# A change to a kernel

A Trainium2 kernel in raw Bass for eight cores. Each change is traced through the code before it is run; then its result is given, and at the end why.

## The inputs

The reference program's inputs, by name, type and shape, before any split over the cores:

~~~text
L0_attn_x: float32 [16, 256, 128]
L0_attn_w_q: float32 [128, 1024]
L0_attn_w_k: float32 [128, 1024]
L0_attn_w_v: float32 [128, 2048]
L0_attn_w_a: float32 [128, 16]
L0_attn_w_b: float32 [128, 16]
L0_attn_w_g: float32 [128, 2048]
L0_attn_w_out: float32 [2048, 128]
L0_attn_A_log: float32 [16]
L0_attn_dt_bias: float32 [16]
L0_attn_conv_q: float32 [1024, 4]
L0_attn_conv_k: float32 [1024, 4]
L0_attn_conv_v: float32 [2048, 4]
L0_attn_norm_w: float32 [128]
L0_ffn_gate_w: float32 [8, 128]
L0_ffn_wg: float32 [8, 128, 176]
L0_ffn_wu: float32 [8, 128, 176]
L0_ffn_wd: float32 [8, 176, 128]
L0_ffn_swg: float32 [128, 352]
L0_ffn_swu: float32 [128, 352]
L0_ffn_swd: float32 [352, 128]
~~~

## The kernel

This version passes the check below. Parts that the changes do not touch are left out, as marked.

~~~python
from contextlib import ExitStack
import concourse.bass as bass
from concourse import mybir
F32 = mybir.dt.float32
I32 = mybir.dt.int32
BF16 = mybir.dt.bfloat16
ALU = mybir.AluOpType
ACT = mybir.ActivationFunctionType
AX_X = mybir.AxisListType.X
CORES = 8
P = 128
HEADS = 16
DK = 64
DV = 128
TAPS = 4
SEQS = 2
PARTS = 2
TILES = SEQS * PARTS
SEQ = PARTS * P
TOKS = SEQS * SEQ
HALF_TOKS = SEQS * P
UNITS = 4
UH = HEADS // UNITS
PAIRS = UH * TILES
SUB = 32
SUBS = P // SUB
HALF = P // 2
EXPERTS = 8
INTER = 176
# ... lines 30 to 38 stand in the diff
Q_SCALE = DK ** -0.5
NO_DECAY = -(2.0 ** 15)
C_ID, C_LE, C_GT, C_IND = 0, P, 2 * P, 3 * P
C_END = C_IND + SUB
ORDER = {
    "sync": """
        sub_out.0 sub_out.1 sub_in.0 sub_out.2 sub_out.3 sub_done.0 sub_in.1 blocks.0 blocks.1 sub_done.1
        blocks.2 blocks.3 experts_in store.0 store.1""",
    "tensor": """
        open>0 proj.0.0>1 ab>2 proj.0.1>3 proj.0.2>4 proj.0.3>5 proj.1.0>6 vproj.0.0>7 proj.1.1>0 vproj.0.1>2
        proj.1.2>1 vproj.0.2>3 proj.1.3>4 vproj.0.3>5 proj.2.0>6 proj.2.1>7 proj.2.2>0 norms.0>1 proj.2.3>2
        normsT.0>4 proj.3.0>1 decay.0.0>6 proj.3.1>4 decay.0.1>3 decay.0.2>6 decay.0.3>3 norms.1>7 decay.1.0>6
# ... lines 51 to 71 left out
    "scalar": """
# ... lines 73 to 82 left out
        vsilu.2.0 vsilu.2.1 W64.2.1 Y32.3 vt.2.0 vt.2.1 vt.2.2 TY.3 vt.2.3 turn.1.1 Y64.3.0 vproj.3.0 y.2.0
        vproj.3.1 Y64.3.1 vproj.3.2 state.2 vproj.3.3 vsilu.3.0 o.2.0 squares.2.0 vsilu.3.1 WY.3 y.2.1 vt.3.0
        W64.3.0 vt.3.1 o.2.1 y.3.0 squares.2.1 W64.3.1 vt.3.2 state.3 vt.3.3 o.3.0 gate.3.0 squares.3.0 gate.3.1
        turn.2.0 gate.3.2 turn.2.1 gate.3.3 y.3.1 o.3.1 turn.3.0 squares.3.1 hT.0 up.0.0.0 logits.0 up.0.0.1
        turn.3.1 up.0.0.2 up.0.1.0 up.0.1.1 up.0.1.2 up.0.2.0 up.0.2.1 up.0.2.2 up.0.3.0 hT.1 up.0.3.1 up.0.3.2
        logits.1 up.0.4.0 up.0.4.1 up.0.4.2 up.1.0.0 up.1.0.1 up.1.0.2 up.1.1.0 up.1.1.1 up.1.1.2 up.1.2.0
        up.1.2.1 up.1.2.2 up.1.3.0 up.1.3.1 up.1.3.2 up.1.4.0 up.1.4.1 up.1.4.2""",
    "vector": """
        open ab conv.0.0 conv.0.1 log_decays.0 conv.0.2 log_decays.1 conv.0.3 log_decays.2 conv.1.0 log_decays.3
# ... lines 92 to 143 stand in the diff
    for word in ORDER[engine].split():
        name, *at = word.split(">")[0].split(".")
        out.append((name, *map(int, at)))
    return out
def banks_of():
    return [[int(b) for b in word.split(">")[1]] for word in ORDER["tensor"].split()]
def fills_of(step):
    what, *at = step
    by_parity = {"kk": 1, "qk": 1, "y": 1, "o": 1, "turn": 1, "ks": 0, "qs": 0}
    if what == "open":
# ... lines 154 to 159 left out
def build_layer(nc, x, w_q, w_k, w_v, w_a, w_b, w_g, w_out, A_log, dt_bias, conv_q, conv_k, conv_v,
# ... lines 161 to 164 left out
    place, bank_of, before, held = {}, {}, {}, {}
# ... lines 166 to 173 left out
    with ExitStack() as ctx:
        def sb(name, shape, dt=F32):
            return ctx.enter_context(nc.sbuf_tensor(name, shape, dt))
        def sem(name):
            return ctx.enter_context(nc.semaphore(name))
# ... lines 179 to 201 left out
        xin = sb("xin", [P, TILES, P])
        xn = sb("xn", [P, TILES, P])
# ... lines 204 to 215 left out
        ktok = [t[:, :, :].rearrange("p m (h d) -> p m h d", h=2) for t in (xn, sb("ktok", [P, 4, P]))]
# ... lines 217 to 227 left out
        hT = xT
        wexp = sb("wexp", [P, TILES, EXPERTS])
        sub_in = nc.dram_tensor("sub_in", (UNITS, PAIRS, SUBS, SUB, SUB), F32, kind="Internal").ap()
        sub_out = nc.dram_tensor("sub_out", (2, UNITS, PAIRS, SUBS, SUB, SUB), F32, kind="Internal").ap()
        def rows(name, n=HEADS):
            return sb(name, [P, TILES, n])[:, :, :]
        early = state[:, 0].rearrange("p m d -> p (m d)")
        ab_arg, ab_exp = (early[:, i * TILES * 2 * HEADS:(i + 1) * TILES * 2 * HEADS].rearrange("p (c n) -> p c n", c=TILES) for i in range(2))
# ... lines 236 to 248 stand in the diff
        def bank(*key):
            return banks[bank_of[key]]
        filled = {k: sem(f"{k}_filled") for k in kinds}
        read = {k: sem(f"{k}_read") for k in kinds}
        def await_fill(eng, *key):
            eng.wait_ge(filled[key[0]], place[key])
        def await_read(eng, *key):
            eng.wait_ge(read[key[0]], place[key])
        x_in, ab_in, small_in, con_in, qk0_in, qk_in, v0_in, gate_in, o_in, route_in = (
            sem(n) for n in ("x_in", "ab_in", "small_in", "con_in", "qk0_in", "qk_in", "v0_in", "gate_in",
                             "o_in", "route_in"))
        up_in, down_in = sem("up_in"), sem("down_in")
        decay_row_ready, x_normed, ab_args, ab_exps, g_ready = (
            sem(n) for n in ("decay_row_ready", "x_normed", "ab_args", "ab_exps", "g_ready"))
        proj_tap, vproj_tap, gm_ready, bars_ready, conv_done, vconv_done = (
            sem(n) for n in ("proj_tap", "vproj_tap", "gm_ready", "bars_ready", "conv_done", "vconv_done"))
        k_silu, q_silu, k_squares, q_squares, v_silu = (
            sem(n) for n in ("k_silu", "q_silu", "k_squares", "q_squares", "v_silu"))
        m_ready, r_ready, sub_stored, sub_loaded, inv_solved, inv_stored = (
            sem(n) for n in ("m_ready", "r_ready", "sub_stored", "sub_loaded", "inv_solved", "inv_stored"))
        blocks_in, right_in = ([sem(f"{n}{i}") for i in range(2)] for n in ("blocks_in", "right_in"))
        t_zeroed, kscaled, gamma_negated, o_squared, gated, w_o_scaled, units_set, neg_b_ready, weighed = (
            sem(n) for n in ("t_zeroed", "kscaled", "gamma_negated", "o_squared", "gated", "w_o_scaled", "units_set", "neg_b_ready", "weighed"))
# ... lines 272 to 278 stand in the diff
            return v.unsqueeze(3).broadcast_to([P, v.shape[1], v.shape[2], n])
        def by_pair(v):
            return v.rearrange("p (s k) t -> p s k t", s=SEQS)
        def flat(v):
            return v.rearrange("p m t -> p (m t)")
        def by_seq(v):
            return v.rearrange("p (s t) -> p s t", s=SEQS)
        def of_part(t, part):
            return t[:, SEQS * part:SEQS * (part + 1)]
        def tok_cols(part, seq):
            return slice(SEQ * seq + P * part, SEQ * seq + P * (part + 1))
# ... lines 290 to 294 left out
        with nc.Block() as block:
            @block.sync
            def _(sp):
                sp.dma_start(xin[:, 0::SEQS, :], x[0].rearrange("(c p) d -> p c d", p=P)).then_inc(x_in, 16)
# ... lines 299 to 307 left out
                sp.dma_start(taps_v[:, :, :], conv_v.rearrange("(j p) w -> p j w", p=P)).then_inc(v0_in, 16)
# ... lines 309 to 313 left out
                def sub_out_step(u):
                    await_read(sp, "kk", u, 1, 1)
# ... lines 316 to 318 left out
                def sub_in_step(pair):
                    sp.wait_ge(sub_stored, 16 * SUBS * 2 * (pair + 1))
                    sp.dma_start(sub_n[pair], sub_in[2 * pair:2 * pair + 2].rearrange("u g b s t -> (u g b) s t")).then_inc(sub_loaded, 16)
                def sub_done_step(pair):
                    for m, t in ((0, sub_w[pair]), (1, sub_t[pair])):
                        sp.wait_ge(inv_solved, 2 * pair + m + 1)
                        sp.dma_start(sub_out[m, 2 * pair:2 * pair + 2].rearrange("u g b s t -> (u g b) s t"), t).then_inc(inv_stored, 16)
# ... lines 326 to 335 left out
                def experts_in():
# ... lines 337 to 339 left out
                    await_fill(sp, "vproj", UNITS - 1, 3)
                    sp.dma_start(w_up2[:, 0:EXPERTS * INTER].rearrange("p (e i) -> p e i", e=EXPERTS), wu.rearrange("e h i -> h e i")).then_inc(up_in, 16)
                    sp.dma_start(w_up2[:, EXPERTS * INTER:], swu).then_inc(up_in, 16)
                    await_fill(sp, "gate", UNITS - 1, TILES - 1)
# ... lines 344 to 350 left out
                def store(h):
                    await_read(sp, "down", h, EXPERTS // 2, 1)
                    sp.dma_start(out.rearrange("s (c p) d -> p c s d", p=P)[:, h], xin[:, SEQS * h:SEQS * (h + 1), :]).then_inc(stored, 16)
                mine = {"experts_in": experts_in, "store": store, "sub_out": sub_out_step, "sub_in": sub_in_step, "sub_done": sub_done_step, "blocks": blocks_step}
# ... lines 355 to 359 left out
            def _(pe):
# ... lines 361 to 363 left out
                def claim(*key):
                    if key in before:
                        await_read(pe, *before[key])
                def open_step():
                    pe.wait_ge(warm_up_set, 1)
                    zeros = flat(y64[:, 0:P // HALF, :])
                    for _ in range(WARM_UPS):
                        mm(bank("xT")[:, 0:P], zeros, zeros)
                    pe.wait_ge(con_in, 16)
                    for c in range(TILES):
                        pe.wait_ge(x_normed, c + 1)
                        last = T.transpose(bank("xT")[:, tok_cols(c // SEQS, c % SEQS)], xn[:, c, :], ident)
                    last.then_inc(filled["xT"], 1)
                def ab_():
                    claim("ab")
                    pe.wait_ge(ab_in, 32)
                    await_read(pe, "xT")
                    for c in range(TILES):
                        last = mm(bank("ab")[:, 2 * HEADS * c:2 * HEADS * (c + 1)], xT[:, tok_cols(c // SEQS, c % SEQS)], w_ab[:, :])
                    last.then_inc(filled["ab"], 1)
                def gam():
                    claim("gam")
                    pe.wait_ge(g_ready, 1)
                    mm(bank("gam")[:, 0:SEQS * HEADS], le_mask, g_tok[:, SEQS:, :]).then_inc(filled["gam"], 1)
                def proj(u, i):
                    claim("proj", u, i)
                    pe.wait_ge(*((qk0_in, 64) if u == 0 else (qk_in, 32)))
                    await_read(pe, "xT")
                    at = (HEADS * DK if i < 2 else 0) + UH * DK * u + P * (i % 2)
                    mm(bank("proj", u, i)[:, :], w_qk[:, at:at + P], xT[:, :]).then_inc(filled["proj"], 1)
                def decay(u, g):
# ... lines 395 to 399 left out
                    mm(bank("decay", u, g)[:, :], ident16, bars16[:, :].unsqueeze(1).broadcast_to([P, 4, P]),
                       start=False).then_inc(filled["decay"], 1)
                def norms(u):
# ... lines 403 to 406 left out
                    last.then_inc(filled["norms"], 1)
                def normsT(u):
                    claim("normsT", u)
                    await_read(pe, "norms", u)
                    for c in range(TILES):
                        last = T.transpose(bank("normsT", u)[:, P * c:P * (c + 1)], squares_of(u)[:, 0, tok_cols(c // SEQS, c % SEQS)], ident)
                    last.then_inc(filled["normsT"], 1)
# ... lines 414 to 423 left out
                def kk(u, part):
                    pe.wait_ge(k_silu, u + 1)
                    both_parities(("kk", u, part), u, part, lambda par, seq, k2, m: (head_T(u, k2, par, part, seq),) * 2)
                def qk(u, part):
# ... lines 428 to 435 left out
                def vt(u, g):
# ... lines 437 to 441 left out
                    last.then_inc(filled["vt"], 1)
                def gate(u, c):
                    claim("gate", u, c)
                    pe.wait_ge(gate_in, 16)
                    mm(bank("gate", u, c)[:, :], xT[:, tok_cols(c // SEQS, c % SEQS)],
                       w_gate[:, UH * DV * u:UH * DV * (u + 1)]).then_inc(filled["gate"], 1)
# ... lines 448 to 455 left out
                def TY(u):
                    claim("TY", u)
                    pe.wait_ge(blocks_in[u % 2], 16 * 5 * (u // 2 + 1))
                    await_read(pe, "Y32", u)
# ... lines 460 to 463 left out
                def WY(u):
                    claim("WY", u)
                    pe.wait_ge(blocks_in[u % 2], 16 * 5 * (u // 2 + 1))
                    await_read(pe, "Y32", u)
# ... lines 468 to 473 left out
                def Y64(u, h):
                    claim("Y64", u, h)
                    await_read(pe, "TY", u)
# ... lines 477 to 480 left out
                def W64(u, h):
                    claim("W64", u, h)
                    await_read(pe, "Y64", u, h)
                    await_read(pe, "WY", u)
# ... lines 485 to 487 left out
                def ktok_(u):
# ... lines 489 to 491 left out
                    last.then_inc(filled["ktok"], 1)
                def y(u, part):
                    await_read(pe, "W64", u, part)
                    for par in range(2):
# ... lines 496 to 499 left out
                        else:
                            await_read(pe, "ks", u, par)
# ... lines 502 to 533 left out
                def attn(u, part):
                    claim("attn", u, part)
                    pe.wait_ge(w_o_scaled, 1)
                    await_read(pe, "turn", u, part, 1)
# ... lines 538 to 541 left out
                    last.then_inc(filled["attn"], 1)
                def hidden_T(h):
# ... lines 544 to 547 left out
                    for seq in range(SEQS):
                        pe.wait_ge(h_normed, SEQS * h + seq + 1)
                        last = T.transpose(bank("hT", h)[:, P * seq:P * (seq + 1)], xn[:, SEQS * h + seq, :], ident)
                    last.then_inc(filled["hT"], 1)
                def logits(h):
                    claim("logits", h)
                    pe.wait_ge(route_in, 16)
                    await_read(pe, "hT", h)
# ... lines 556 to 558 left out
                    last.then_inc(filled["logits"], 1)
                def up(h, i, j):
                    pe.wait_ge(up_in, 64)
                    await_read(pe, "hT", h)
# ... lines 563 to 577 left out
                    last.then_inc(filled["up"], 1)
                def down(h, i):
                    pe.wait_ge(down_in, 16 * 6)
                    pe.wait_ge(down_zeroed, 1)
                    await_read(pe, "up", h, i, 2)
# ... lines 583 to 586 left out
                    for seq in range(SEQS):
# ... lines 588 to 595 left out
                        for e in range(2):
                            r = slice(HALF * e, HALF * (e + 1))
                            last = mm(bank("down", h, i, e)[:, t], z[r, 2, t], w_down[r, n, 2, :], start=False)
                            if seq == SEQS - 1:
                                last.then_inc(filled["down"], 1)
                    if i == 0:
                        last.then_inc(filled["down"], 1)
                mine = {"open": open_step, "ab": ab_, "gam": gam, "proj": proj, "decay": decay, "norms": norms, "normsT": normsT, "kk": kk, "qk": qk, "vproj": vproj,
# ... lines 604 to 610 left out
            def _(act):
                A = nc.scalar
                act.dma_start(xin[:, 1::SEQS, :], x[1].rearrange("(c p) d -> p c d", p=P)).then_inc(x_in, 16)
# ... lines 614 to 619 left out
                def open_step():
                    await_fill(act, "xT")
                    A.activation(xT[:, :], bank("xT")[:, :], ACT.Copy).then_inc(read["xT"], 1)
# ... lines 623 to 625 left out
                def gam():
                    await_fill(act, "gam")
                    A.activation(gamma.rearrange("p s h -> p (s h)"), bank("gam")[:, 0:SEQS * HEADS], ACT.Exp).then_inc(read["gam"], 1)
# ... lines 629 to 635 left out
                def decay_exp(u, g):
                    await_fill(act, "decay", u, g)
                    A.activation(flat(eb[:, u, g]), bank("decay", u, g)[:, :], ACT.Exp).then_inc(read["decay"], 1)
                def copy_norms(u):
                    await_fill(act, "norms", u)
                    A.activation(squares_of(u)[:, 0, :], bank("norms", u)[:, :], ACT.Copy).then_inc(read["norms"], 1)
# ... lines 642 to 647 left out
                def newest_taps_v(u, i):
# ... lines 649 to 651 left out
                    A.activation(vT[:, i, :], bank("vproj", u, i)[:, :], ACT.Copy,
                                 scale=taps_v[:, UH * u + i, TAPS - 1:TAPS]).then_inc(vproj_tap, 1)
# ... lines 654 to 657 left out
                def copy_v(u, g):
                    await_fill(act, "vt", u, g)
                    A.activation(flat(vr[:, u % 2, g]), bank("vt", u, g)[:, :], ACT.Copy).then_inc(read["vt"], 1)
# ... lines 661 to 704 left out
                def squares(u, part):
                    for par in range(2):
                        g = 2 * part + par
                        if part:
                            await_read(act, "qs", u, par)
                        else:
                            await_read(act, "o", u, 0, par)
# ... lines 712 to 724 left out
                def route_exp(h):
                    await_read(act, "logits", h)
                    A.activation(of_part(rt[1], h), of_part(rt[0], h), ACT.Exp).then_inc(route_exps, 1)
                def silu_up(h, i, j):
                    m = place["up", h, i, j] - 1
                    rows_ = min(P, SHARED - P * j) if i == 0 else P
                    await_fill(act, "up", h, i, j)
                    if m >= 4:
                        act.wait_ge(read["up"], m - 3)
                    A.activation(silu_of[0:rows_, m % 4, :], bank("up", h, i, j)[0:rows_, 0:HALF_TOKS], ACT.Silu).then_inc(up_silu, 1)
                mine = {"open": open_step, "ab": ab_, "gam": gam, "proj": newest_taps_qk, "decay": decay_exp,
# ... lines 736 to 743 left out
            def _(dve):
                V = nc.vector
                steps = [0]
                def link(ins):
                    steps[0] += 1
                    ins.then_inc(dve_step, 1)
                    dve.wait_ge(dve_step, steps[0])
                chain = {}
                def chain_wait(name):
                    if name in chain:
                        dve.wait_ge(dve_step, chain[name])
                def chain_mark(name, ins):
# ... lines 756 to 774 stand in the diff
                    steps[0] += TILES
                    dve.wait_ge(dve_step, steps[0])
                    for c in range(TILES):
# ... lines 778 to 786 stand in the diff
                    return v.unsqueeze(1).broadcast_to([P, TILES, HEADS])
                def open_step():
                    for e in range(EXPERTS):
                        V.memset(rank_row[:, e:e + 1], float(EXPERTS - e))
                    dve.wait_ge(x_in, 16 * SEQS)
                    layernorm()
                def decay_args():
                    dve.wait_ge(decay_row_ready, 1)
                    link(V.tensor_scalar(decay_row[:, :], decay_row[:, :], -1.0, None, ALU.mult))
                    await_fill(dve, "ab")
                    ab = bank("ab")[:, 0:TILES * 2 * HEADS].rearrange("p (c n) -> p c n", c=TILES)
                    link(V.tensor_tensor(lin, ab[:, :, 0:HEADS], every_tile(dt_row[:, :]), ALU.add))
                    V.tensor_copy(ab_arg[:, :, HEADS:], ab[:, :, HEADS:]).then_inc(read["ab"], 1)
                    V.scalar_tensor_tensor(out=ab_arg[:, :, 0:HEADS], in0=lin, scalar=-1.0, in1=lin, op0=ALU.mult,
                                           op1=ALU.max).then_inc(ab_args, 1)
                def log_decays(k):
# ... lines 803 to 805 left out
                    chain_wait("log_decays")
                    def series(n):
                        return lambda: V.scalar_tensor_tensor(out=t3, in0=t3, scalar=1.0 / n, in1=t2, op0=ALU.add, op1=ALU.mult)
                    ins = [
# ... lines 810 to 822 left out
                    if k == 15:
                        ins.then_inc(g_ready, 1)
                    else:
                        chain_mark("log_decays", ins)
                def conv(what, u, i, dst, t, tap_done):
# ... lines 828 to 830 left out
                    for d in range(2, TAPS):
                        ins = V.scalar_tensor_tensor(out=dst[:, :, d:], in0=src[:, :, 0:SEQ - d], scalar=t[:, TAPS - 1 - d:TAPS - d],
# ... lines 833 to 835 left out
                    ins.then_inc(read[what], 1)
                def conv_qk(u, i):
                    conv("proj", u, i, qkT[:, u, i, :], (taps_k if i < 2 else taps_q)[:, 2 * u + i % 2, :], proj_tap)
                def conv_v(u, i):
                    conv("vproj", u, i, vT[:, i, :], taps_v[:, UH * u + i, :], vproj_tap)
                def of_unit(t, u):
                    return t[:, :, UH * u:UH * (u + 1)]
                def norms(u):
                    await_fill(dve, "normsT", u)
                    z = z_qk[:, u]
                    V.tensor_scalar(z.rearrange("p c (i h) -> p c i h", h=2),
# ... lines 847 to 853 stand in the diff
                    V.scalar_tensor_tensor(out=of_unit(neg_b, u), in0=rk, scalar=-1.0, in1=of_unit(beta_tok, u),
                                           op0=ALU.mult, op1=ALU.mult).then_inc(neg_b_ready, 1)
                def kk(u, part):
                    for par in range(2):
                        g = 2 * part + par
# ... lines 859 to 875 stand in the diff
                def solve(pair, j, k):
                    rows_, cols = j + 1, SUB - 1 - j
                    n, w = sub_n[pair], sub_w[pair]
                    prod = sub_t[pair].rearrange("p a b -> p (a b)")[:, 0:rows_ * cols].rearrange("p (a b) -> p a b", a=rows_)
                    if j == 0 and k == 0:
                        dve.wait_ge(units_set, 2 * pair + 2)
                        dve.wait_ge(sub_loaded, 16 * (pair + 1))
                    chain_wait(f"solve{pair}")
                    if k == 0:
                        chain_mark(f"solve{pair}", V.tensor_tensor(prod, w[:, 0:rows_, j].unsqueeze(2).broadcast_to([P, rows_, cols]),
                                                                   n[:, j, j + 1:].unsqueeze(1).broadcast_to([P, rows_, cols]), ALU.mult))
                        return
                    ins = V.tensor_tensor(w[:, 0:rows_, j + 1:], w[:, 0:rows_, j + 1:], prod, ALU.add)
                    if j < SUB - 2:
                        chain_mark(f"solve{pair}", ins)
                    else:
                        ins.then_inc(inv_solved, 1)
                def sub_done(pair):
                    dve.wait_ge(inv_solved, 2 * pair + 1)
                    V.tensor_copy(sub_t[pair], sub_w[pair].rearrange("p a b -> p b a")).then_inc(inv_solved, 1)
                def qk(u, part):
# ... lines 897 to 902 left out
                    for par in range(2):
                        e = flat(eb[:, u, 2 * part + par])
                        await_fill(dve, "qk", u, part, par)
                        V.scalar_tensor_tensor(out=e, in0=bank("qk", u, part, par)[:, :], scalar=-1.0, in1=e, op0=ALU.mult,
                                               op1=ALU.mult).then_inc(read["qk"], 1)
                def ktok_use(u):
                    dve.wait_ge(kscaled, 2 * u + 2)
                    await_fill(dve, "ktok", u)
                    V.tensor_tensor(ktok[u % 2].rearrange("p m h d -> p (m h) d"),
                                    bank("ktok", u)[:, :].rearrange("p (n d) -> p n d", d=DK),
                                    kscale[:, u].rearrange("p s h -> p (s h)").unsqueeze(2).broadcast_to([P, 2 * UH, DK]),
                                    ALU.mult).then_inc(read["ktok"], 1)
                def from_state(what, u, t):
                    for par in range(2):
# ... lines 917 to 921 left out
                        else:
                            await_read(dve, "o", u, 1, par)
# ... lines 924 to 929 left out
                def sums(u, part):
                    dve.wait_ge(o_squared, 2 * u + part + 1)
                    dve.wait_ge(q_floor, u + 1)
                    V.scalar_tensor_tensor(out=of_part(o_z[:, u], part), in0=of_part(o_ssq[:, u], part), scalar=1.0 / DV,
                                           in1=of_part(z_qk[:, u, :, UH:], part), op0=ALU.mult, op1=ALU.add).then_inc(o_z_ready, 1)
                def gating(u, part):
                    for par in range(2):
                        g = 2 * part + par
                        await_read(dve, "gate", u, SEQS * part + 1)
                        dve.wait_ge(o_fac_ready, 2 * u + part + 1)
                        for m, (seq, k2) in enumerate(pairs_of):
                            h = 2 * k2 + par
                            v = vr[:, u % 2, g, m, :]
                            last = V.scalar_tensor_tensor(out=v, in0=v, scalar=o_fac[:, u, SEQS * part + seq, h:h + 1],
                                                          in1=sgate[:, u % 2, g, m, :], op0=ALU.mult, op1=ALU.mult)
                        last.then_inc(gated, 1)
                def attn(u, part):
                    await_fill(dve, "attn", u, part)
                    if u:
                        await_read(dve, "attn", u - 1, part)
                    to = flat(of_part(xin, part))
# ... lines 951 to 958 stand in the diff
                            ins = V.bn_stats(stats[:, c, :], xin[:, c, :])
                    elif k == 1:
# ... lines 961 to 972 stand in the diff
                    return v.unsqueeze(2).broadcast_to([P, SEQS, EXPERTS])
                def logits(h, k):
                    top = of_part(rtmax, h)
                    scores = bank("logits", h)[:, 0:SEQS * EXPERTS].rearrange("p (c e) -> p c e", c=SEQS)
                    if k == 0:
                        await_fill(dve, "logits", h)
                        chain_mark("route", V.tensor_reduce(out=top, in_=scores, axis=AX_X, op=ALU.max))
                    else:
                        chain_wait("route")
                        V.tensor_tensor(of_part(rt[0], h), scores, over_experts(top), ALU.subtract).then_inc(read["logits"], 1)
                def route(h, k):
# ... lines 984 to 988 left out
                    chain_wait("route")
# ... lines 990 to 1004 left out
                def up(h, i, j):
                    m = place["up", h, i, j] - 1
                    rows_ = min(P, SHARED - P * j) if i == 0 else P
                    await_fill(dve, "up", h, i, j)
                    dve.wait_ge(up_silu, m + 1)
                    if i >= 2:
                        await_fill(dve, "down", h, i - 2, min(i - 2, 1))
                    V.tensor_tensor(z_of[0:rows_, h, i % 2, j, :], bank("up", h, i, j)[0:rows_, HALF_TOKS:], silu_of[0:rows_, m % 4, :],
                                    ALU.mult).then_inc(read["up"], 1)
                def down(h, i):
                    if i == 0:
                        await_fill(dve, "down", h, i, 0)
                        to = flat(of_part(xin, h))
                        V.tensor_tensor(to, bank("down", h, i, 0)[:, 0:HALF_TOKS], to, ALU.add).then_inc(read["down"], 1)
                        return
                    chain_wait("route")
                    for e in range(2):
                        await_fill(dve, "down", h, i, e)
                        dve.wait_ge(read["down"], place["down", h, i, e] - 1)
                        for seq in range(SEQS):
                            c = SEQS * h + seq
                            n = 2 * (i - 1) + e
# ... lines 1027 to 1033 stand in the diff
                        "gating": gating, "attn": attn, "hnorm": hidden_norm, "logits": logits, "route": route, "up": up, "down": down}
                for what, *at in steps_of("vector"):
                    if what in mine:
                        mine[what](*at)
            @block.gpsimd
# ... lines 1039 to 1050 stand in the diff
                    G.memset(sub_w[pair], 0.0).then_inc(units_set, 1)
                    pool.wait_ge(units_set, 2 * pair + 1)
                    G.memset(sub_w[pair].rearrange("p a b -> p (a b)")[:, 0:area:SUB + 1], 1.0).then_inc(units_set, 1)
                def gam():
                    await_read(pool, "gam")
                    G.tensor_scalar(neg_gamma, gamma, -1.0, None, ALU.mult).then_inc(gamma_negated, 1)
                def experts_in():
                    await_fill(pool, "gate", UNITS - 1, TILES - 1)
                    pool.wait_ge(r_ready, 4 * UNITS)
                    for lo in (0, HALF):
                        last = G.memset(w_down[lo:lo + HALF - REST, 0:EXPERTS // 2, 2, :], 0.0)
                    last.then_inc(down_zeroed, 1)
                def gm_step(u, g):
# ... lines 1064 to 1066 left out
                    if n > 2:
                        pool.wait_ge(filled["decay"], n - 2)
# ... lines 1069 to 1071 left out
                def add_tap(dst, buffer, done):
                    dst, src = by_seq(dst), by_seq(buffer)
                    G.tensor_tensor(dst[:, :, 1:], dst[:, :, 1:], src[:, :, 0:SEQ - 1], ALU.add).then_inc(done, 1)
                def conv_add(u, i):
                    await_read(pool, "proj", u, i)
                    add_tap(qkT[:, u, i, :], squares_of(u)[:, i, :], conv_done)
                def vconv_add(u, i):
                    await_read(pool, "vproj", u, i)
                    add_tap(vT[:, i, :], flat(vr[:, u % 2, i]), vconv_done)
                def weigh(u, g):
                    pool.wait_ge(neg_b_ready, u + 1)
                    await_read(pool, "decay", u, g)
                    e = by_pair(eb[:, u, g])
                    G.tensor_tensor(e, e, over_cols(at_unit(neg_b, u, g // 2, g % 2), P), ALU.mult).then_inc(weighed, 1)
                def lengthen(u, g):
                    part, par = g // 2, g % 2
                    await_read(pool, "vt", u, g)
# ... lines 1089 to 1100 stand in the diff
def layout_constants():
    import numpy as np
    i = np.arange(P)[:, None]
    j = np.arange(P)[None, :]
    parts = [i == j, i <= j, i > j, i // HALF == np.arange(SUB)[None, :]]
    return np.ascontiguousarray(np.concatenate(parts, axis=1).astype(np.float32))
_INS = ["L0_attn_x", "L0_attn_w_q", "L0_attn_w_k", "L0_attn_w_v", "L0_attn_w_a", "L0_attn_w_b", "L0_attn_w_g",
        "L0_attn_w_out", "L0_attn_A_log", "L0_attn_dt_bias", "L0_attn_conv_q", "L0_attn_conv_k", "L0_attn_conv_v",
# ... lines 1109 to 1132 left out
~~~

## The check

Each version is built for the chip and then run in the instruction-level simulator with its race detector on. The run must end, and the outputs must be finite and agree with the reference within bounds. A version can fail by a data race, a semaphore race, a deadlock, NaN or inf, wrong values, a read of memory that it has not written, or a refusal by the build. The simulator fills memory that was never written with NaN and refuses most reads of bytes that still belong to an earlier tile.

## Change 1, to the kernel above

~~~diff
--- before.py
+++ after.py
@@ -30,9 +30,7 @@
 REST = INTER - P
 SHARED = 2 * INTER
 HID = EXPERTS * INTER + SHARED
-RSQRT_STEPS = 11
 WARM_UPS = 16
-RSQRT_MAGIC = float(0x5F3759DF)
 LN_EPS = 1e-5
 L2_EPS = 1e-6
 RMS_EPS = 1e-5
@@ -92,52 +90,49 @@
         vconv.0.0 log_decays.4 w_o log_decays.5 conv.1.1 log_decays.6 log_decays.7 log_decays.8 log_decays.9
         log_decays.10 log_decays.11 log_decays.12 conv.1.2 log_decays.13 vconv.0.1 log_decays.14 conv.1.3
         log_decays.15 log_decays.16 log_decays.17 log_decays.18 conv.2.0 normsT.0 vconv.0.2 conv.2.1 conv.2.2
-        conv.2.3 normsT.1 conv.3.0 factor.0.0 conv.3.1 kk.0.0 conv.3.2 kk.0.1 vconv.0.3 kk.1.0 factor.0.1 factor.0.2
-        factor.0.3 kk.1.1 factor.0.4 qk.0.0 factor.0.5 ktok.0 factor.0.6 factor.0.7 factor.0.8 qk.0.1 conv.3.3
-        factor.0.9 factor.0.10 factor.0.11 solve.0.0.0 solve.0.0.1 solve.0.1.0 solve.0.1.1 solve.0.2.0 solve.0.2.1
-        solve.0.3.0 solve.0.3.1 solve.0.4.0 solve.0.4.1 solve.0.5.0 solve.0.5.1 solve.0.6.0 solve.0.6.1 solve.0.7.0
-        solve.0.7.1 solve.0.8.0 solve.0.8.1 solve.0.9.0 solve.0.9.1 solve.0.10.0 solve.0.10.1 solve.0.11.0
-        solve.0.11.1 solve.0.12.0 solve.0.12.1 solve.0.13.0 solve.0.13.1 solve.0.14.0 solve.0.14.1 solve.0.15.0
-        solve.0.15.1 solve.0.16.0 solve.0.16.1 solve.0.17.0 solve.0.17.1 solve.0.18.0 solve.0.18.1 solve.0.19.0
-        normsT.2 solve.0.19.1 solve.0.20.0 solve.0.20.1 solve.0.21.0 solve.0.21.1 solve.0.22.0 solve.0.22.1 kk.2.0
-        solve.0.23.0 solve.0.23.1 kk.2.1 solve.0.24.0 solve.0.24.1 solve.0.25.0 normsT.3 solve.0.25.1 factor.1.0
-        solve.0.26.0 factor.1.1 solve.0.26.1 factor.1.2 solve.0.27.0 factor.1.3 solve.0.27.1 vconv.1.0 solve.0.28.0
-        kk.3.0 solve.0.28.1 factor.1.4 solve.0.29.0 vconv.1.1 solve.0.29.1 factor.1.5 solve.0.30.0 kk.3.1
-        solve.0.30.1 vconv.1.2 sub_done.0 qk.1.0 vconv.1.3 qk.1.1 ktok.1 qk.2.0 solve.1.0.0 factor.1.6 solve.1.0.1
-        factor.1.7 solve.1.1.0 factor.1.8 solve.1.1.1 qk.2.1 solve.1.2.0 factor.1.9 solve.1.2.1 factor.1.10
-        solve.1.3.0 qk.3.0 solve.1.3.1 solve.1.4.0 factor.1.11 solve.1.4.1 solve.1.5.0 solve.1.5.1 solve.1.6.0
-        solve.1.6.1 solve.1.7.0 solve.1.7.1 solve.1.8.0 solve.1.8.1 solve.1.9.0 solve.1.9.1 solve.1.10.0
-        solve.1.10.1 solve.1.11.0 solve.1.11.1 solve.1.12.0 solve.1.12.1 solve.1.13.0 solve.1.13.1 solve.1.14.0
-        solve.1.14.1 solve.1.15.0 solve.1.15.1 solve.1.16.0 solve.1.16.1 solve.1.17.0 solve.1.17.1 solve.1.18.0
-        solve.1.18.1 solve.1.19.0 solve.1.19.1 solve.1.20.0 solve.1.20.1 solve.1.21.0 solve.1.21.1 solve.1.22.0
-        solve.1.22.1 solve.1.23.0 qk.3.1 solve.1.23.1 solve.1.24.0 solve.1.24.1 solve.1.25.0 solve.1.25.1
-        solve.1.26.0 solve.1.26.1 solve.1.27.0 solve.1.27.1 solve.1.28.0 solve.1.28.1 solve.1.29.0 ks.0 ktok.2
-        solve.1.29.1 sums.0.0 solve.1.30.0 solve.1.30.1 sub_done.1 gating.0.0 qs.0 ks.1 sums.0.1 attn.0.0 gating.0.1
-        sums.1.0 qs.1 vconv.2.0 attn.0.1 gating.1.0 sums.1.1 vconv.2.1 vconv.2.2 vconv.2.3 attn.1.0 gating.1.1
-        ktok.3 vconv.3.0 vconv.3.1 vconv.3.2 vconv.3.3 ks.2 attn.1.1 sums.2.0 gating.2.0 qs.2 sums.2.1 gating.2.1
-        ks.3 sums.3.0 attn.2.0 gating.3.0 attn.2.1 qs.3 attn.3.0 hnorm.0.0 hnorm.0.1 hnorm.0.2 hnorm.0.3 hnorm.0.4
-        hnorm.0.5 hnorm.0.6 hnorm.0.7 hnorm.0.8 sums.3.1 hnorm.0.9 hnorm.0.10 hnorm.0.11 hnorm.0.12 hnorm.0.13
-        hnorm.0.14 gating.3.1 up.0.0.0 logits.0.0 logits.0.1 route.0.0 route.0.1 route.0.2 route.0.3 route.0.4
-        route.0.5 route.0.6 up.0.0.1 route.0.7 route.0.8 route.0.9 route.0.10 up.0.0.2 route.0.11 up.0.1.0
-        route.0.12 up.0.1.1 route.0.13 route.0.14 attn.3.1 route.0.15 hnorm.1.0 route.0.16 hnorm.1.1 route.0.17
-        hnorm.1.2 up.0.1.2 route.0.18 hnorm.1.3 route.0.19 hnorm.1.4 down.0.0 hnorm.1.5 hnorm.1.6 hnorm.1.7
-        hnorm.1.8 up.0.2.0 hnorm.1.9 hnorm.1.10 hnorm.1.11 hnorm.1.12 down.0.1 hnorm.1.13 up.0.2.1 hnorm.1.14
-        up.0.2.2 up.0.3.0 logits.1.0 up.0.3.1 logits.1.1 up.0.3.2 down.0.2 route.1.0 route.1.1 route.1.2 route.1.3
-        route.1.4 route.1.5 down.0.3 up.0.4.0 route.1.6 up.0.4.1 route.1.7 route.1.8 up.0.4.2 route.1.9 route.1.10
-        up.1.0.0 route.1.11 route.1.12 route.1.13 up.1.0.1 route.1.14 route.1.15 route.1.16 route.1.17 down.0.4
-        route.1.18 up.1.0.2 route.1.19 up.1.1.0 up.1.1.1 down.1.0 up.1.1.2 up.1.2.0 up.1.2.1 down.1.1 up.1.2.2
-        up.1.3.0 up.1.3.1 down.1.2 up.1.3.2 up.1.4.0 up.1.4.1 down.1.3 up.1.4.2 down.1.4""",
+        conv.2.3 normsT.1 conv.3.0 conv.3.1 kk.0.0 conv.3.2 kk.0.1 vconv.0.3 kk.1.0 kk.1.1 qk.0.0 ktok.0 qk.0.1
+        conv.3.3 solve.0.0.0 solve.0.0.1 solve.0.1.0 solve.0.1.1 solve.0.2.0 solve.0.2.1 solve.0.3.0 solve.0.3.1
+        solve.0.4.0 solve.0.4.1 solve.0.5.0 solve.0.5.1 solve.0.6.0 solve.0.6.1 solve.0.7.0 solve.0.7.1 solve.0.8.0
+        solve.0.8.1 solve.0.9.0 solve.0.9.1 solve.0.10.0 solve.0.10.1 solve.0.11.0 solve.0.11.1 solve.0.12.0
+        solve.0.12.1 solve.0.13.0 solve.0.13.1 solve.0.14.0 solve.0.14.1 solve.0.15.0 solve.0.15.1 solve.0.16.0
+        solve.0.16.1 solve.0.17.0 solve.0.17.1 solve.0.18.0 solve.0.18.1 solve.0.19.0 normsT.2 solve.0.19.1
+        solve.0.20.0 solve.0.20.1 solve.0.21.0 solve.0.21.1 solve.0.22.0 solve.0.22.1 kk.2.0 solve.0.23.0
+        solve.0.23.1 kk.2.1 solve.0.24.0 solve.0.24.1 solve.0.25.0 normsT.3 solve.0.25.1 solve.0.26.0 solve.0.26.1
+        solve.0.27.0 solve.0.27.1 vconv.1.0 solve.0.28.0 kk.3.0 solve.0.28.1 solve.0.29.0 vconv.1.1 solve.0.29.1
+        solve.0.30.0 kk.3.1 solve.0.30.1 vconv.1.2 sub_done.0 qk.1.0 vconv.1.3 qk.1.1 ktok.1 qk.2.0 solve.1.0.0
+        solve.1.0.1 solve.1.1.0 solve.1.1.1 qk.2.1 solve.1.2.0 solve.1.2.1 solve.1.3.0 qk.3.0 solve.1.3.1
+        solve.1.4.0 solve.1.4.1 solve.1.5.0 solve.1.5.1 solve.1.6.0 solve.1.6.1 solve.1.7.0 solve.1.7.1 solve.1.8.0
+        solve.1.8.1 solve.1.9.0 solve.1.9.1 solve.1.10.0 solve.1.10.1 solve.1.11.0 solve.1.11.1 solve.1.12.0
+        solve.1.12.1 solve.1.13.0 solve.1.13.1 solve.1.14.0 solve.1.14.1 solve.1.15.0 solve.1.15.1 solve.1.16.0
+        solve.1.16.1 solve.1.17.0 solve.1.17.1 solve.1.18.0 solve.1.18.1 solve.1.19.0 solve.1.19.1 solve.1.20.0
+        solve.1.20.1 solve.1.21.0 solve.1.21.1 solve.1.22.0 solve.1.22.1 solve.1.23.0 qk.3.1 solve.1.23.1
+        solve.1.24.0 solve.1.24.1 solve.1.25.0 solve.1.25.1 solve.1.26.0 solve.1.26.1 solve.1.27.0 solve.1.27.1
+        solve.1.28.0 solve.1.28.1 solve.1.29.0 ks.0 ktok.2 solve.1.29.1 sums.0.0 solve.1.30.0 solve.1.30.1
+        sub_done.1 gating.0.0 qs.0 ks.1 sums.0.1 attn.0.0 gating.0.1 sums.1.0 qs.1 vconv.2.0 attn.0.1 gating.1.0
+        sums.1.1 vconv.2.1 vconv.2.2 vconv.2.3 attn.1.0 gating.1.1 ktok.3 vconv.3.0 vconv.3.1 vconv.3.2 vconv.3.3
+        ks.2 attn.1.1 sums.2.0 gating.2.0 qs.2 sums.2.1 gating.2.1 ks.3 sums.3.0 attn.2.0 gating.3.0 attn.2.1 qs.3
+        attn.3.0 hnorm.0.0 hnorm.0.1 hnorm.0.2 sums.3.1 hnorm.0.12 hnorm.0.3 gating.3.1 up.0.0.0 logits.0.0
+        logits.0.1 route.0.0 route.0.1 route.0.2 route.0.3 route.0.4 route.0.5 route.0.6 up.0.0.1 route.0.7
+        route.0.8 route.0.9 route.0.10 up.0.0.2 route.0.11 up.0.1.0 route.0.12 up.0.1.1 route.0.13 route.0.14
+        attn.3.1 route.0.15 hnorm.1.0 route.0.16 hnorm.1.1 route.0.17 hnorm.1.2 up.0.1.2 route.0.18 route.0.19
+        down.0.0 up.0.2.0 hnorm.1.12 down.0.1 up.0.2.1 hnorm.1.3 up.0.2.2 up.0.3.0 logits.1.0 up.0.3.1 logits.1.1
+        up.0.3.2 down.0.2 route.1.0 route.1.1 route.1.2 route.1.3 route.1.4 route.1.5 down.0.3 up.0.4.0 route.1.6
+        up.0.4.1 route.1.7 route.1.8 up.0.4.2 route.1.9 route.1.10 up.1.0.0 route.1.11 route.1.12 route.1.13
+        up.1.0.1 route.1.14 route.1.15 route.1.16 route.1.17 down.0.4 route.1.18 up.1.0.2 route.1.19 up.1.1.0
+        up.1.1.1 down.1.0 up.1.1.2 up.1.2.0 up.1.2.1 down.1.1 up.1.2.2 up.1.3.0 up.1.3.1 down.1.2 up.1.3.2 up.1.4.0
+        up.1.4.1 down.1.3 up.1.4.2 down.1.4""",
     "gpsimd": """
-        set_units.0 conv_add.0.0 conv_add.0.1 conv_add.0.2 conv_add.0.3 conv_add.1.0 vconv_add.0.0 conv_add.1.1
+        open set_units.0 conv_add.0.0 conv_add.0.1 conv_add.0.2 conv_add.0.3 conv_add.1.0 vconv_add.0.0 conv_add.1.1
         conv_add.1.2 vconv_add.0.1 conv_add.1.3 decay.0.0 decay.0.1 conv_add.2.0 decay.0.2 vconv_add.0.2 decay.0.3
         weigh.0.0 decay.1.0 weigh.0.1 decay.1.1 weigh.0.2 decay.1.2 weigh.0.3 decay.1.3 weigh.1.0 conv_add.2.1
         weigh.1.1 conv_add.2.2 weigh.1.2 conv_add.2.3 weigh.1.3 decay.2.0 conv_add.3.0 decay.2.1 vconv_add.0.3
-        decay.2.2 conv_add.3.1 decay.2.3 conv_add.3.2 set_units.1 decay.3.0 conv_add.3.3 decay.3.1 decay.3.2 vt.0.0
-        decay.3.3 gam vt.0.1 weigh.2.0 weigh.2.1 weigh.2.2 weigh.2.3 vt.0.2 weigh.3.0 weigh.3.1 vt.0.3 weigh.3.2
-        vconv_add.1.0 weigh.3.3 vconv_add.1.1 vconv_add.1.2 vconv_add.1.3 vt.1.0 vt.1.1 vt.1.2 vt.1.3 root.0.0
-        root.0.1 root.1.0 vconv_add.2.0 vconv_add.2.1 vconv_add.2.2 vconv_add.2.3 root.1.1 vt.2.0 vt.2.1 vt.2.2
-        vt.2.3 vconv_add.3.0 vconv_add.3.1 vconv_add.3.2 vconv_add.3.3 vt.3.0 vt.3.1 root.2.0 vt.3.2 vt.3.3 root.2.1
-        experts_in root.3.0 root.3.1""",
+        decay.2.2 conv_add.3.1 decay.2.3 conv_add.3.2 set_units.1 decay.3.0 conv_add.3.3 decay.3.1 decay.3.2
+        k_root.0 vt.0.0 decay.3.3 gam k_root.1 vt.0.1 weigh.2.0 weigh.2.1 weigh.2.2 weigh.2.3 vt.0.2 k_root.2
+        weigh.3.0 weigh.3.1 vt.0.3 weigh.3.2 vconv_add.1.0 weigh.3.3 k_root.3 vconv_add.1.1 vconv_add.1.2
+        vconv_add.1.3 vt.1.0 vt.1.1 vt.1.2 vt.1.3 o_root.0.0 o_root.0.1 o_root.1.0 vconv_add.2.0 vconv_add.2.1
+        vconv_add.2.2 vconv_add.2.3 o_root.1.1 vt.2.0 vt.2.1 vt.2.2 vt.2.3 vconv_add.3.0 vconv_add.3.1 vconv_add.3.2
+        vconv_add.3.3 vt.3.0 vt.3.1 o_root.2.0 vt.3.2 vt.3.3 o_root.2.1 experts_in o_root.3.0 hnorm.0 o_root.3.1
+        hnorm.1""",
 }
 def steps_of(engine):
     out = []
@@ -236,13 +231,13 @@
         lin, t1, t2, t3 = (early[:, i * TILES * HEADS:(i + 1) * TILES * HEADS].rearrange("p (c n) -> p c n", c=TILES) for i in range(4, 8))
         g_tok, beta_tok, m_tok, neg_b = (rows(n) for n in ("g_tok", "beta_tok", "m_tok", "neg_b"))
         z_qk = sb("z_qk", [P, UNITS, TILES, 2 * UH])
-        rs_k, tmp_k = (sb(n, [P, UNITS, TILES, UH]) for n in ("rs_k", "tmp_k"))
-        minus_half = sb("minus_half", [P, SEQS, UH])[:, :, :]
+        r_k = sb("r_k", [P, UNITS, TILES, UH])
+        halves = sb("halves", [P, 2, TILES, UH])
         gamma, neg_gamma = (sb(n, [P, SEQS, HEADS])[:, :, :] for n in ("gamma", "neg_gamma"))
         o_ssq, o_fac, o_z = (sb(n, [P, UNITS, TILES, UH]) for n in ("o_ssq", "o_fac", "o_z"))
         stats = sb("stats", [P, TILES, 6])
         mv = sb("mv", [P, TILES, 2])
-        ln_tmp = sb("ln_tmp", [P, 3, TILES])
+        var, rstd = (sb(n, [P, TILES])[:, :] for n in ("var", "rstd"))
         rt = [early[:, i * TILES * EXPERTS:(i + 1) * TILES * EXPERTS].rearrange("p (c e) -> p c e", c=TILES) for i in range(6)]
         rtmax, rtsum = sb("rtmax", [P, TILES])[:, :], sb("rtsum", [P, TILES])[:, :]
         banks = [ctx.enter_context(nc.psum_tensor(f"bank{i}", [P, TOKS], F32)) for i in range(8)]
@@ -272,7 +267,7 @@
         h_normed, route_exps, up_silu, down_zeroed, warm_up_set, stored = (
             sem(n) for n in ("h_normed", "route_exps", "up_silu", "down_zeroed", "warm_up_set", "stored"))
         dve_step = sem("dve_step")
-        q_floor, o_z_ready, o_fac_ready, half_set = (sem(n) for n in ("q_floor", "o_z_ready", "o_fac_ready", "half_set"))
+        q_floor, o_z_ready, o_fac_ready, half_set, var_ready, rstd_ready = (sem(n) for n in ("q_floor", "o_z_ready", "o_fac_ready", "half_set", "var_ready", "rstd_ready"))
         def at_unit(t, u, part, par):
             return t[:, SEQS * part:SEQS * (part + 1), UH * u + par:UH * (u + 1):2]
         def over_cols(v, n):
@@ -756,19 +751,6 @@
                     steps[0] += 1
                     chain[name] = steps[0]
                     ins.then_inc(dve_step, 1)
-                def rsqrt_step(y, z, tmp, k):
-                    if k == 0:
-                        return V.tensor_scalar(tmp.bitcast(I32), z.bitcast(I32), 1, None, ALU.logical_shift_right)
-                    if k == 1:
-                        return V.tensor_scalar(y.bitcast(I32), tmp.bitcast(I32), -1.0, RSQRT_MAGIC, ALU.mult, ALU.add)
-                    if k % 3 == 2:
-                        return V.tensor_tensor(tmp, y, y, ALU.mult)
-                    if k % 3 == 0:
-                        return V.scalar_tensor_tensor(out=tmp, in0=tmp, scalar=-0.5, in1=z, op0=ALU.mult, op1=ALU.mult)
-                    return V.scalar_tensor_tensor(out=y, in0=tmp, scalar=1.5, in1=y, op0=ALU.add, op1=ALU.mult)
-                def rsqrt(y, z, tmp):
-                    for k in range(RSQRT_STEPS):
-                        link(rsqrt_step(y, z, tmp, k))
                 def layernorm():
                     for c in range(TILES):
                         V.bn_stats(stats[:, c, :], xin[:, c, :]).then_inc(dve_step, 1)
@@ -778,9 +760,8 @@
                         V.bn_aggr(mv[:, c, :], stats[:, c, :]).then_inc(dve_step, 1)
                     steps[0] += TILES
                     dve.wait_ge(dve_step, steps[0])
-                    var, rstd, tmp = (ln_tmp[:, i, :] for i in range(3))
-                    link(V.tensor_scalar(var, mv[:, :, 1], LN_EPS, None, ALU.add))
-                    rsqrt(rstd, var, tmp)
+                    V.tensor_scalar(var, mv[:, :, 1], LN_EPS, None, ALU.add).then_inc(var_ready, 1)
+                    dve.wait_ge(rstd_ready, 1)
                     for c in range(TILES):
                         V.tensor_scalar(xn[:, c, :], xin[:, c, :], mv[:, c, 0:1], rstd[:, c:c + 1], ALU.subtract, ALU.mult).then_inc(x_normed, 1)
                 def every_tile(v):
@@ -847,7 +828,7 @@
                                     bank("normsT", u)[:, :].rearrange("p (c i r) -> p c i r", c=TILES, i=4)[:, :, :, 0:2], L2_EPS, None,
                                     ALU.add).then_inc(read["normsT"], 1)
                     await_read(dve, "normsT", u)
-                    rk = tmp_k[:, u]
+                    rk = r_k[:, u]
                     V.tensor_scalar(z[:, :, UH:], z[:, :, UH:], RMS_EPS / Q_SCALE ** 2, None, ALU.mult).then_inc(q_floor, 1)
                     link(V.reciprocal(rk, z[:, :, 0:UH]))
                     chain_wait("log_decays")
@@ -859,17 +840,6 @@
                         await_fill(dve, "kk", u, part, par)
                         dve.wait_ge(weighed, 4 * u + g + 1)
                         V.tensor_tensor(flat(nt[:, u, g]), bank("kk", u, part, par)[:, :], flat(eb[:, u, g]), ALU.mult).then_inc(read["kk"], 1)
-                def factor(pair, k):
-                    units = slice(2 * pair, 2 * pair + 2)
-                    z, rs, tmp = z_qk[:, units, :, 0:UH], rs_k[:, units], tmp_k[:, units]
-                    if k == 0:
-                        dve.wait_ge(neg_b_ready, 2 * pair + 2)
-                    chain_wait("factor")
-                    if k < RSQRT_STEPS:
-                        chain_mark("factor", rsqrt_step(rs, z, tmp, k))
-                    else:
-                        for u in (2 * pair, 2 * pair + 1):
-                            V.tensor_tensor(of_unit(m_tok, u), z_qk[:, u, :, 0:UH], rs_k[:, u], ALU.mult).then_inc(m_ready, 1)
                 def scale_w_o():
                     dve.wait_ge(o_in, 32)
                     V.tensor_scalar(w_o[:, :, :], w_o[:, :, :], norm_col[:, 0:1], None, ALU.mult).then_inc(w_o_scaled, 1)
@@ -951,8 +921,8 @@
                     V.tensor_tensor(to, bank("attn", u, part)[:, 0:HALF_TOKS], to, ALU.add).then_inc(read["attn"], 1)
                 def hidden_norm(h, k):
                     tiles = range(SEQS * h, SEQS * (h + 1))
-                    var, rstd, tmp = (ln_tmp[:, i, SEQS * h:SEQS * (h + 1)] for i in range(3))
-                    chain_wait("ln")
+                    if k < 3:
+                        chain_wait("ln")
                     if k == 0:
                         await_read(dve, "attn", UNITS - 1, h)
                         for c in tiles:
@@ -961,12 +931,12 @@
                         for c in tiles:
                             ins = V.bn_aggr(mv[:, c, :], stats[:, c, :])
                     elif k == 2:
-                        ins = V.tensor_scalar(var, of_part(mv, h)[:, :, 1], LN_EPS, None, ALU.add)
-                    elif k < RSQRT_STEPS + 3:
-                        ins = rsqrt_step(rstd, var, tmp, k - 3)
+                        V.tensor_scalar(var[:, SEQS * h:SEQS * (h + 1)], of_part(mv, h)[:, :, 1], LN_EPS, None, ALU.add).then_inc(var_ready, 1)
+                        return
                     else:
+                        dve.wait_ge(rstd_ready, h + 2)
                         for c in tiles:
-                            V.tensor_scalar(xn[:, c, :], xin[:, c, :], mv[:, c, 0:1], ln_tmp[:, 1, c:c + 1], ALU.subtract, ALU.mult).then_inc(h_normed, 1)
+                            V.tensor_scalar(xn[:, c, :], xin[:, c, :], mv[:, c, 0:1], rstd[:, c:c + 1], ALU.subtract, ALU.mult).then_inc(h_normed, 1)
                         return
                     chain_mark("ln", ins)
                 def over_experts(v):
@@ -1027,7 +997,7 @@
                             last = V.scalar_tensor_tensor(out=xin[:, c, :], in0=bank("down", h, i, e)[:, P * seq:P * (seq + 1)],
                                                           scalar=wexp[:, c, n:n + 1], in1=xin[:, c, :], op0=ALU.mult, op1=ALU.add)
                         last.then_inc(read["down"], 1)
-                mine = {"open": open_step, "ab": decay_args, "log_decays": log_decays, "conv": conv_qk, "vconv": conv_v, "normsT": norms, "factor": factor,
+                mine = {"open": open_step, "ab": decay_args, "log_decays": log_decays, "conv": conv_qk, "vconv": conv_v, "normsT": norms,
                         "kk": kk, "w_o": scale_w_o, "solve": solve, "sub_done": sub_done,
                         "qk": qk, "ktok": ktok_use, "ks": lambda u: from_state("ks", u, neg_gamma),
                         "qs": lambda u: from_state("qs", u, gamma), "sums": sums,
@@ -1039,12 +1009,13 @@
             def _(pool):
                 G = nc.gpsimd
                 G.memset(y64[:, 0:P // HALF, :], 0.0).then_inc(warm_up_set, 1)
+                for i, exponent in enumerate((-0.5, 0.5)):
+                    G.memset(halves[:, i], exponent).then_inc(half_set, 1)
+                pool.wait_ge(half_set, 2)
                 pool.wait_ge(con_in, 16)
                 G.tensor_copy(ident16[:, :], ident).then_inc(bars_ready, 1)
                 G.tensor_scalar(bars16[:, :], gt_mask, NO_DECAY, None, ALU.mult).then_inc(bars_ready, 1)
                 G.memset(tinv[0:SUB, :, :, SUB:HALF], 0.0).then_inc(t_zeroed, 1)
-                G.memset(minus_half, -0.5).then_inc(half_set, 1)
-                pool.wait_ge(half_set, 1)
                 def set_units(pair):
                     if pair:
                         await_read(pool, "proj", UNITS - 1, 3)
@@ -1089,12 +1060,22 @@
                     pool.wait_ge(m_ready, u + 1)
                     v = by_pair(vr[:, u % 2, g])
                     G.tensor_tensor(v, v, over_cols(at_unit(m_tok, u, part, par), DV), ALU.mult).then_inc(r_ready, 1)
-                def root(u, part):
+                def o_root(u, part):
+                    pool.wait_ge(o_z_ready, 2 * u + part + 1)
                     if (u, part) == (3, 0):
                         pool.wait_ge(down_zeroed, 1)
-                    pool.wait_ge(o_z_ready, 2 * u + part + 1)
-                    G.tensor_tensor(of_part(o_fac[:, u], part), of_part(o_z[:, u], part), minus_half, ALU.pow).then_inc(o_fac_ready, 1)
-                mine = {"root": root, "set_units": set_units, "gam": gam, "experts_in": experts_in, "decay": gm_step, "weigh": weigh, "conv_add": conv_add, "vconv_add": vconv_add, "vt": lengthen}
+                    G.tensor_tensor(of_part(o_fac[:, u], part), of_part(o_z[:, u], part), halves[:, 0, 0:SEQS], ALU.pow).then_inc(o_fac_ready, 1)
+                def k_root(u):
+                    await_read(pool, "normsT", u)
+                    G.tensor_tensor(m_tok[:, :, UH * u:UH * (u + 1)], z_qk[:, u, :, 0:UH], halves[:, 1], ALU.pow).then_inc(m_ready, 1)
+                def x_root(n, tiles):
+                    pool.wait_ge(var_ready, n)
+                    G.tensor_tensor(rstd[:, tiles], var[:, tiles], halves[:, 0, 0, 0:tiles.stop - tiles.start], ALU.pow).then_inc(rstd_ready, 1)
+                def open_step():
+                    x_root(1, slice(0, TILES))
+                def hnorm(h):
+                    x_root(h + 2, slice(SEQS * h, SEQS * (h + 1)))
+                mine = {"open": open_step, "hnorm": hnorm, "k_root": k_root, "o_root": o_root, "set_units": set_units, "gam": gam, "experts_in": experts_in, "decay": gm_step, "weigh": weigh, "conv_add": conv_add, "vconv_add": vconv_add, "vt": lengthen}
                 for what, *at in steps_of("gpsimd"):
                     if what in mine:
                         mine[what](*at)
~~~

### Trace

1. The hunks in order.
 - Constants: `RSQRT_STEPS` and `RSQRT_MAGIC` go.
 - Vector order: all `factor.*` words go. `hnorm.0.*` becomes `0 1 2`, `sums.3.1`, `12`, `3`. `hnorm.1.*` becomes `0 1 2`, later `12`, later `3`.
 - Gpsimd order: `open`, `k_root.0..3`, `hnorm.0` and `hnorm.1` are added, and `root` becomes `o_root`.
 - Buffers: `rs_k`, `tmp_k`, `minus_half` and `ln_tmp` go; `r_k`, `halves`, `var` and `rstd` come.
 - Semaphores: `var_ready` and `rstd_ready` are added.
 - DVE: `rsqrt_step`, `rsqrt` and `factor` go. `layernorm` and `hidden_norm` hand the root to Pool.
 - Pool: two memsets of `halves` and new functions `k_root`, `x_root`, `open_step`, `hnorm`.

2. Who writes `halves` before its first read? `G.memset(halves[:, i], exponent)` runs for -0.5 and 0.5, each with an increment, then `pool.wait_ge(half_set, 2)`. Both slots are complete before any pow. This wait matters because it orders the two memsets before the pow calls that read `halves` on the same engine.

3. Shapes of the pow calls.
 - `x_root(1, slice(0, 4))`: `rstd[:, 0:4]`, `var[:, 0:4]` and `halves[:, 0, 0, 0:4]` are all [128, 4], and UH is 4.
 - `hnorm(1)`: slice(2, 4) gives [128, 2] on all three.
 - `o_root`: [128, 2, 4] against `halves[:, 0, 0:2]`, matching.
 - `k_root`: [128, 4, 4] against `halves[:, 1]`, matching.
 All lie in SBUF, and pow by `tensor_tensor` on gpsimd already occurs in the passing code's `root`. Shapes and engine agree.

4. Start-up handshake. Pool waits `con_in` 16, then `var_ready` 1. DVE waits only `x_in` and its own chain, adds LN_EPS with `.then_inc(var_ready, 1)`, then waits `rstd_ready` 1. Pool's preceding work needs no product of layernorm, so there is no cycle. `x_normed` still reaches 4.

5. The removed `factor` carried `wait_ge(neg_b_ready, 2 * pair + 2)` and the `m_ready` increments, two per pair and four in all. `k_root(u)` adds one per u, also four. Its input `z_qk[:, u, :, 0:UH]` is written by the instruction that increments `read["normsT"]`, and `await_read(pool, "normsT", u)` covers it. The following DVE write touches only columns `UH:`. Mathematically z·rsqrt(z) = z^0.5, so m is unchanged. Reuse inside `lengthen` is closed by `pool.wait_ge(m_ready, u + 1)`: `k_root.0` precedes `vt.0.0`, and `k_root.1` precedes every `vt.1.*`.

6. Could `k_root.2` or `k_root.3` stall Pool in a cycle? `k_root.2` stands after `weigh.2.3`, which already required `neg_b_ready` 3, set by DVE's `normsT.2`. `k_root.3` stands after `weigh.3.3`, which needed `neg_b_ready` 4. Neither adds a new dependence. `r_k` is written by `reciprocal` under `link`, then read; ordered.

7. The late handshake. DVE `hnorm.0.2` raises `var_ready` to 2, and `hnorm.1.2` to 3. Pool `hnorm.0` waits 2 and raises `rstd_ready` to 2; `hnorm.1` waits 3 and raises it to 3. DVE waits `h + 2`, that is 2 and 3. Pool's `hnorm.0` sits behind `experts_in` and `o_root.3.0`; the latter needs `sums.3.0`, which DVE has already issued. `o_root.3.1` needs `sums.3.1`, issued before DVE's wait for the root. No cycle appears here.

8. Does dropping `chain_wait("ln")` for k ≥ 3 leave `mv` unguarded? `bn_aggr` marks "ln" at k = 1, k = 2 waits for it, and `rstd_ready` 2 follows from k = 2's completed write. `mv` has landed before the normalisation.

9. What do the words `hnorm.0.12` and `hnorm.0.3` do? `steps_of` appends every word, and the DVE loop calls `mine[what](*at)`, so `hidden_norm(0, 12)` and `hidden_norm(0, 3)` both run. The branches are `k == 0`, `k == 1`, `k == 2` and `else`. Both 12 and 3 land in `else`, which waits `rstd_ready` 2 and runs, for c in 0, 1, `V.tensor_scalar(xn[:, c, :], ...).then_inc(h_normed, 1)`. In the old code 12 was a rsqrt step; now it is a full normalisation.

10. Run by hand for h = 0: `hnorm.0.12` writes xn[0] (`h_normed` = 1) and xn[1] (2). `hnorm.0.3` writes xn[0] again (3) and xn[1] again (4). PE's `hidden_T(0)` does `pe.wait_ge(h_normed, 1)` and transposes `xn[:, 0, :]`, then waits 2 and transposes `xn[:, 1, :]`. Does anything hold DVE's second pair until PE has read? The only wait in that branch is `rstd_ready` ≥ 2, already satisfied, with no `await_fill(dve, "hT", 0)`. Does anything hold PE back until the second pair is done? Lines 544 to 547 are left out, so some other wait may stand there. The printed waits require 1 and 2 only, which the first pair meets. The DVE write of xn[0] at count 3 and the PE read released at count 1 are unordered.

11. The doubled count reaches h = 1. `hidden_T(1)` waits `SEQS * h + seq + 1`, namely 3 and 4. Both values are already reached by the repeated h = 0 writes, before `hnorm.1.12` has written xn[2] or xn[3]. PE may therefore transpose tiles 2 and 3 in their older contents, racing the DVE writes. `hnorm.1.3` then rewrites them after `up.0.2.1`, long after the wait. If that early read happened, values would also be wrong for the second half.

12. Would this instead be a semaphore race? All `h_normed` increments come from DVE, a strict FIFO engine, so each threshold is met by one definite increment. The disorder is between memory accesses. It is no hang either: counts only exceed what is awaited.

13. Ranking. The repeated write of xn[0] against PE's read at hT.0 is met first and depends on no unusual schedule, since nothing printed orders the pair. The premature release of hT.1 follows later. The new roots, exponents and handshakes hold. The forecast is a data race on `xn`, with wrong values only as the secondary outcome.

Verdict before the run: it fails with a data race (chance of passing: 4 in 100).

### Result

The version failed with a data race.

~~~text
RaceCondition: Single-core race (core 0)
WRITE(xn) without proper synchronization with prior op WRITE(xn) which is DVE instruction #436, but this WRITE is only synchronized with DVE instructions through #434.
Prior Instruction I-3629 : DVE TensorScalarPtr wait:S[rstd_ready]>=2 out=[dt.float32@xn_set:[[512, 128], [1, 128]]] in=[dt.float32@xin_set:[[512, 128], [1, 128]], dt.float32@mv_set:[[8, 128], [1, 1]], dt.float32@rstd_set:[[4, 128], [1, 1]]] op0=AluOpType.subtract reverse0=False op1=AluOpType.mult reverse1=False apply_transpose=False is_tensor_scalar_addr=False is_scalar_tensor_tensor=False is_tensor_tensor_scan=False negate_second_output=False  update:S[h_normed]++1
Current Instruction I-3632 : DVE TensorScalarPtr wait:S[rstd_ready]>=2 out=[dt.float32@xn_set:[[512, 128], [1, 128]]] in=[dt.float32@xin_set:[[512, 128], [1, 128]], dt.float32@mv_set:[[8, 128], [1, 1]], dt.float32@rstd_set:[[4, 128], [1, 1]]] op0=AluOpType.subtract reverse0=False op1=AluOpType.mult reverse1=False apply_transpose=False is_tensor_scalar_addr=False is_scalar_tensor_tensor=False is_tensor_tensor_scan=False negate_second_output=False  update:S[h_normed]++1
~~~

## Trying a fix

Steps 9 to 11 found this fault. I-3629 and I-3632 are the two `xn` writes from `hnorm.0.12` and `hnorm.0.3`: #436 is the prior one, #434 the current one's synchronization limit. Each `12` word must go; each `3` holds the old `14`'s place.

~~~diff
--- before.py
+++ after.py
@@ -112,9 +112,9 @@
         sums.1.1 vconv.2.1 vconv.2.2 vconv.2.3 attn.1.0 gating.1.1 ktok.3 vconv.3.0 vconv.3.1 vconv.3.2 vconv.3.3
         ks.2 attn.1.1 sums.2.0 gating.2.0 qs.2 sums.2.1 gating.2.1 ks.3 sums.3.0 attn.2.0 gating.3.0 attn.2.1 qs.3
-        attn.3.0 hnorm.0.0 hnorm.0.1 hnorm.0.2 sums.3.1 hnorm.0.12 hnorm.0.3 gating.3.1 up.0.0.0 logits.0.0
+        attn.3.0 hnorm.0.0 hnorm.0.1 hnorm.0.2 sums.3.1 hnorm.0.3 gating.3.1 up.0.0.0 logits.0.0
         logits.0.1 route.0.0 route.0.1 route.0.2 route.0.3 route.0.4 route.0.5 route.0.6 up.0.0.1 route.0.7
         route.0.8 route.0.9 route.0.10 up.0.0.2 route.0.11 up.0.1.0 route.0.12 up.0.1.1 route.0.13 route.0.14
         attn.3.1 route.0.15 hnorm.1.0 route.0.16 hnorm.1.1 route.0.17 hnorm.1.2 up.0.1.2 route.0.18 route.0.19
-        down.0.0 up.0.2.0 hnorm.1.12 down.0.1 up.0.2.1 hnorm.1.3 up.0.2.2 up.0.3.0 logits.1.0 up.0.3.1 logits.1.1
+        down.0.0 up.0.2.0 down.0.1 up.0.2.1 hnorm.1.3 up.0.2.2 up.0.3.0 logits.1.0 up.0.3.1 logits.1.1
         up.0.3.2 down.0.2 route.1.0 route.1.1 route.1.2 route.1.3 route.1.4 route.1.5 down.0.3 up.0.4.0 route.1.6
         up.0.4.1 route.1.7 route.1.8 up.0.4.2 route.1.9 route.1.10 up.1.0.0 route.1.11 route.1.12 route.1.13
~~~

Each half now writes its two tiles once, so `h_normed` ends at 4 and PE's waits for 1 to 4 each meet the right tile. `hnorm.1.3` stands between `up.0.2.1` and `up.0.2.2`, where `hnorm.1.14` stood in the passing order, so no new stall is expected. The remaining risk is a second fault later in the run, such as a left-out wait that relied on a removed step; that seems small. Chance of passing: 92 in 100.

The patched version passed the check.

The pass confirms that the two `12` words were surplus: each half is still normalised, by its `3` word. The try says too much with "Steps 9 to 11 found this fault": they found the repeated step and its extra counts, but not the pair of DVE writes that the message reports. The patch cures the fault. It removes a repeated step, adds no wait and gives up no part of the change. The removal of `hnorm.1.12` was not tested apart from that of `hnorm.0.12`, so its need is argued from the code alone, and the patched version was not run on a chip.

## Why change 1 failed

The deciding rule is the message's: the second of two DVE writes of the same bytes must be synchronized with the first, and the only wait between these two, `rstd_ready` ≥ 2, does not cover the first. In the old kernel only k = 14 wrote `xn` in `hidden_norm`, once per half, while 12 was a `rsqrt_step` between `chain_wait("ln")` and `chain_mark`.

The two reported writes carry equal values, so that pair alone should be harmless on a chip. The doubled counts are a real defect there; whether TensorE would read tiles 2 and 3 early depends on left-out lines (not run).

The trace in hindsight. Step 9 decided it. Step 13 is false where it says "The repeated write of xn[0] against PE's read at hT.0 is met first"; the reported pair is two DVE writes of `xn`. Step 10 looked only for a hold against PE's read and missed the absence of a wait that covers the first call's writes between the two calls on DVE. Steps 10 and 11 rest partly on the left-out lines of `hidden_T` and on the tensor order. The early release in step 11 is gone from the patched version, where counts 3 and 4 come from `hnorm.1.3`. The pass also supports steps 2 to 8 on the new Pool roots, in the simulator only.

To carry over. When a step function loses numbered branches, look up every remaining number in the order list and see which branch it now reaches. A leftover number that falls into `else` repeats its writes and its increments, so check both the unguarded second write and each wait that counts them.
